# A change to a kernel

A Trainium2 kernel in raw Bass. Each change is traced through the code before it is run; then its result is given, and at the end why.

## The inputs

From the reference program:

~~~python
kernel_name = 'mk_vit_tower_cls_d2_tok_img1024_r4_108501'
~~~

The reference program's inputs, by name, type and shape:

~~~text
x: float32 [8, 1, 512, 256]
cls_tok: float32 [1, 1, 256]
L0_tok_w_qkv: float32 [768, 256]
L0_tok_b_qkv: float32 [768]
L0_tok_w_out: float32 [256, 256]
L0_tok_b_out: float32 [256]
L0_attn_W_alpha_w: float32 [256, 256]
L0_attn_W_alpha_b: float32 [256]
L0_attn_W_B_w: float32 [256, 256]
L0_attn_W_B_b: float32 [256]
L0_attn_W_C_w: float32 [256, 256]
L0_attn_W_C_b: float32 [256]
L0_attn_D_param: float32 [256]
L0_attn_ln_w: float32 [256]
L0_attn_ln_b: float32 [256]
L0_ffn_w1: float32 [1024, 256]
L0_ffn_conv_w: float32 [1024, 1, 3]
L0_ffn_conv_b: float32 [1024]
L0_ffn_w2: float32 [256, 1024]
L1_attn_W_in: float32 [1024, 256]
L1_attn_conv_w: float32 [512, 1, 4]
L1_attn_conv_b: float32 [512]
L1_attn_A_log: float32 [512, 16]
L1_attn_W_dt: float32 [512, 64]
L1_attn_b_dt: float32 [512]
L1_attn_W_B: float32 [16, 256]
L1_attn_W_C: float32 [16, 256]
L1_attn_W_out: float32 [256, 512]
L1_ffn_w_gate: float32 [1024, 256]
L1_ffn_w_up: float32 [1024, 256]
L1_ffn_w_down: float32 [256, 1024]
~~~

## The kernel

This version passes the check below. Parts that the changes do not touch are left out, as marked.

~~~python
from contextlib import ExitStack
import numpy as np
import concourse.bass as bass
from concourse import mybir
F32 = mybir.dt.float32
BF16 = mybir.dt.bfloat16
ALU = mybir.AluOpType
ACT = mybir.ActivationFunctionType
AX_X = mybir.AxisListType.X
B, S, D = 8, 512, 256
T = S + 1
P = 128
KT = D // P
H, HD = 16, 16
HG = 4
NG = H // HG
# ... lines 17 to 19 left out
DI, NS, DTR = 512, 16, 64
DT = DI // P
PAIR = 2
TURNS = B // PAIR
EPS = 1e-5
# ... lines 25 to 30 stand in the diff
KROWS = ROWS_MAX + 2
Q_PARTS = (0, 0, 1, 0, 1, 2)
# ... lines 33 to 44 left out
DVE_TILES = 5
POOL_F = (1, 2, 4, 5, 7)
# ... lines 47 to 54 stand in the diff
    return p * len(mine) + mine.index(c) + 1
Q_STEPS = (3, 3, 4, 5)
# ... lines 57 to 61 left out
BETWEEN = {4: (("T2", 1),), 8: (("I2", 1), ("S2", 1)), 16 + 12: (("T3", 0),), 16 + 14: (("I3", 0), ("S3", 0))}
TAIL_FILLS = [("mean4", 0), ("w0", 1), ("var4", 0), ("w1", 1), ("T2", 0), ("mean4", 1), ("I2", 0), ("S2", 0), ("var4", 1)]
for _n, _f in enumerate([(n, p) for p in range(PAIR) for n in GU_ORDER]):
# ... lines 65 to 70 stand in the diff
        for p in range(PAIR):
            order.extend((n, p) for n in names)
    def ln(q):
        each(f"mean{q}")
        each(f"var{q}")
    def quantiser(q):
        if q % 2:
            each(f"T{q}", f"I{q}", f"S{q}")
        else:
            each(f"T{q}")
            each(f"I{q}", f"S{q}")
    order.extend((n, 0) for n in QK_ORDER)
    for a, b in (QK_ORDER[:2], QK_ORDER[2:]):
# ... lines 84 to 95 stand in the diff
            order.append((f"v{(s - CONV_LAG) % HT}c", (s - CONV_LAG) // HT))
    quantiser(1)
# ... lines 98 to 117 left out
NGRP = PAIR * NG
HEADS = PAIR * H
LAG_ST, LAG_PV = 8, 10
# ... lines 121 to 126 stand in the diff
def shift_places():
    todo = [(h, t) for h in range(HEADS) for t in range(QT)]
# ... lines 129 to 147 left out
def plan_units():
    u = []
    for s in range(STEPS):
        for t in range(QT):
            if s < HEADS:
                u.append(("S", s, t))
            if t == M_TILE:
# ... lines 155 to 160 stand in the diff
def build(nc, x, w, scratch, out):
    with ExitStack() as ctx:
        def sb(name, shape, dt=F32):
            return ctx.enter_context(nc.sbuf_tensor(name, shape, dt))
        signals = []
        def signal(name):
            signals.append(ctx.enter_context(nc.semaphore(name)))
            return signals[-1]
# ... lines 169 to 171 left out
        wa = sb("wa", [P, KT, D]); wB = sb("wB", [P, KT, D]); wC = sb("wC", [P, KT, D])
# ... lines 173 to 190 left out
        mean_w = sb("mean_w", [P, P])
        eps = sb("eps", [P, 1]); eps_sq = sb("eps_sq", [P, 1])
# ... lines 193 to 195 left out
        hres = sb("hres", [P, PAIR, KT, T])
# ... lines 197 to 233 left out
        def big_un(p):
            o = p * 2 * W8
            return big[:, o:o + KT * T].rearrange("p (c t) -> p c t", c=KT)
        def big_sq(p):
            o = p * 2 * W8 + KT * T
            return big[:, o:o + KT * T].rearrange("p (c t) -> p c t", c=KT)
# ... lines 240 to 242 left out
        def mid2(p, n):
            o = p * 4 * DT * T + n * KT * T
            return mid[:, o:o + KT * T].rearrange("p (c t) -> p c t", c=KT)
        def mid1(p, n):
            o = p * 4 * DT * T + n * T
            return mid[:, o:o + T]
# ... lines 249 to 251 left out
        def mid_bf(p, n, c):
            o = p * 4 * DT * T + n * KT * T
            return mid[:, o:o + c * T // 2 + c % 2].bitcast(BF16)[:, 0:c * T].rearrange("p (c t) -> p c t", c=c)
# ... lines 255 to 281 left out
        psum = ctx.enter_context(nc.psum_tensor("psum", [P, 8 * BANK], F32))
        def slot(name, p, rows=P):
            s, _ = FILLS[name, p]
            o = s * 2 * BANK + BANK - SPLIT
            return psum[0:rows, o:o + T]
# ... lines 287 to 293 left out
        def unit(key):
            b = UNITS[key] % 3
            return psum[:, b * BANK:(b + 1) * BANK]
# ... lines 297 to 314 left out
        pe_done, act_done, dve_done, pool_done = (
            ctx.enter_context(nc.semaphore(f"{n}_done")) for n in ("pe", "act", "dve", "pool"))
# ... lines 317 to 336 left out
        unit_full = signal("unit_full")
        unit_free = signal("unit_free")
# ... lines 339 to 341 left out
        probs_ready = signal("probs_ready")
# ... lines 343 to 349 left out
        cls_ready = signal("cls_ready")
        ln_centered = signal("ln_centered")
# ... lines 352 to 357 stand in the diff
        l0_scanned = signal("l0_scanned")
        h1_part = signal("h1_part")
        h1_ready = signal("h1_ready")
# ... lines 361 to 377 left out
        h_ready = signal("h_ready")
# ... lines 379 to 438 left out
        def col(name, k=0):
            return vec[:, VEC[name] + k:VEC[name] + k + 1]
# ... lines 441 to 447 stand in the diff
            return PAIR * sum(Q_STEPS[:q]) + p * Q_STEPS[q] + n
        def q_inverse(q, p):
            return q_step(q, p, 4 if q == 3 else 2)
        readers = {}
# ... lines 452 to 460 stand in the diff
                readers[f"S{q}", p] = (rows_copied, 2 * q_of(q, p))
# ... lines 462 to 475 left out
            for c in range(DT):
                readers[f"x{c}", p] = (m_tap, 3 * (DT * p + c) + 3)
# ... lines 478 to 483 stand in the diff
            s, n = FILLS[name, p]
            eng.wait_ge(full[s], n + 1)
# ... lines 486 to 572 left out
        def _(pe):
            pe.wait_ge(setup_pool, SETUP_POOL)
            pe.wait_ge(qk_weights_in, 16 * n_qk)
            def turn_products(i):
# ... lines 577 to 584 left out
                def fill(name, p, products, rows=P):
                    slot_free(name, p)
                    o = slot(name, p, rows)
                    for a, b in ((0, SPLIT), (SPLIT, T)):
                        for n, (lhs, rhs) in enumerate(products):
                            mm = nc.tensor.matmul(o[:, a:b], lhs, rhs[:, a:b], start=(n == 0),
                                                  stop=(n == len(products) - 1))
                    mm.then_inc(full[FILLS[name, p][0]], 1)
                def keep_busy(o, n):
                    for _ in range(n):
                        nc.tensor.matmul(o, w1[:, 0, 0:P], w1[:, 0, 0:BANK], start=True, stop=True)
                def warm(name, p, n):
                    slot_free(name, p)
                    keep_busy(flat_slot(name, p), n)
                def convolve(p, c):
                    slot_free(f"v{c}c", p)
                    o, f = slot(f"v{c}c", p), padded(p, c)
                    for a, b in ((0, SPLIT), (SPLIT, T)):
# ... lines 603 to 625 stand in the diff
                        if q == 3:
                            pe.wait_ge(prod_max, (HT - 1) * (p + 1))
                        else:
                            pe.wait_ge(absmax_part, q_of(q, p))
                        slot_free(f"T{q}", p)
                        for c, (t0, n) in enumerate(CHUNKS):
                            mm = nc.tensor.transpose(chunk(f"T{q}", p, c)[0:n, :], mid1(p, 6)[:, t0:t0 + n], ident[:, :])
                        mm.then_inc(full[FILLS[f"T{q}", p][0]], 1)
                def token_rows(q, pairs=range(PAIR)):
                    for p in pairs:
                        if f"I{q}_{p}" in WARM:
                            warm(f"I{q}", p, WARM[f"I{q}_{p}"])
                        for name, which, step in (("I", 2, q_inverse(q, p)), ("S", 3, q_step(q, p, Q_STEPS[q]))):
                            pe.wait_ge(q_scale, step)
                            slot_free(f"{name}{q}", p)
                            o = slot(f"{name}{q}", p)
                            for c, (t0, n) in enumerate(CHUNKS):
                                mm = nc.tensor.matmul(o[:, t0:t0 + n], tok[0:n, p, which, c:c + 1].broadcast_to([n, P]),
                                                      ident[0:n, 0:n], start=True, stop=True)
                            mm.then_inc(full[FILLS[f"{name}{q}", p][0]], 1)
# ... lines 646 to 680 left out
                def unit_ready(key):
                    if UNITS[key] >= 3:
                        pe.wait_ge(unit_free, UNITS[key] - 2)
# ... lines 684 to 714 left out
                    mm = nc.tensor.matmul(unit(("O", p, c)), wo[:, g, c * P:(c + 1) * P], normed(NG * p + g),
                                          start=(g == 0), stop=(g == NG - 1))
                    if g == NG - 1:
                        mm.then_inc(unit_full, 1)
                for s in range(STEPS):
                    for t in range(QT):
# ... lines 721 to 727 left out
                        if t == M_TILE:
                            for m, (h0, n) in enumerate(MAX_GROUPS):
                                if s == h0 + n:
                                    unit_ready(("M", m))
                                    pe.wait_ge(unit_free, UNITS["S", s - 1, QT - 1] + 1)
                                    nc.tensor.transpose(unit(("M", m))[0:QT * n, 0:P], negmax[:, m % 2, 0:QT * n],
                                                        ident[:, :]).then_inc(unit_full, 1)
# ... lines 735 to 740 left out
                    if s in (O_STEP, O_STEP + 1):
                        unit_ready(("O", 0, s - O_STEP))
# ... lines 743 to 779 stand in the diff
                            pe.wait_ge(q_ready, q_of(0, p))
                        fill(f"f{c}", p, [(w1[:, k, c * P:(c + 1) * P], mid_bf(p, 1, 2)[:, k]) for k in range(KT)])
# ... lines 782 to 787 left out
                for p in range(PAIR):
# ... lines 789 to 798 stand in the diff
                    wt, c = (wx if name[0] == "x" else wz), int(name[1])
                    fill(name, p, [(wt[:, k, c * P:(c + 1) * P], big_un(p)[:, k]) for k in range(KT)])
# ... lines 801 to 807 stand in the diff
                    inputs(f"x{c}", 0)
# ... lines 809 to 813 left out
                for p in range(PAIR):
                    for q in range(QT):
                        o = PAIR * 32 + (QT * p + q) * NS
                        mm = nc.tensor.matmul(flat_slot("first", 0)[:, o:o + NS], bcp[:, p, 1 + q * P:1 + (q + 1) * P],
# ... lines 818 to 902 left out
                for n, c in enumerate(TAIL_ORDER):
# ... lines 904 to 907 left out
                    nc.tensor.matmul(y_psum[:, c], ident[:, :], st(1, PAIR * NS - 1)[:, c], start=False,
# ... lines 909 to 918 stand in the diff
                pe.wait_ge(scanned, DT * NS * PAIR)
                mean4(0)
                pe.wait_ge(c_copied, NS * PAIR)
# ... lines 922 to 933 stand in the diff
                            if part[0] == "T":
                                token_maxima(int(part[1]), (b,))
                            elif part[0] == "I":
                                token_rows(int(part[1]), (b,))
                        if n == 0:
                            pe.wait_ge(q_ready, q_of(2, p))
                        wt, c = (wg if name[0] == "G" else wu), int(name[1])
# ... lines 941 to 967 left out
        def _(act):
            def run(o, a, func, **kw):
                return nc.scalar.activation(o, a, func, **kw)
            def load_ln_exp():
                nc.scalar.preload_act_table_set("natural_log_exp_and_others")
# ... lines 973 to 985 left out
            def turn_functions():
                def copy_rows(q, pairs=range(PAIR)):
                    for p in pairs:
                        for n, name in enumerate(("I", "S")):
                            wait_full(act, f"{name}{q}", p)
                            run(mid1(p, 8 + n), slot(f"{name}{q}", p), ACT.Copy).then_inc(rows_copied, 1)
                def round_last(q, p):
                    o, y = mid_bf(p, 5, HT)[:, DVE_TILES:], big8(p, 0)[:, DVE_TILES:]
                    act.wait_ge(pool_scaled, PAIR * (q // 2) + p + 1)
# ... lines 995 to 1018 stand in the diff
                    run(parts[1][:, 1, c], qkf[:, 1, c], ACT.Copy).then_inc(qk_mid, 1)
                act.wait_ge(qk_low, 4)
                def exponentials(h, u):
# ... lines 1022 to 1027 left out
                    run(probs[:, h // HG % 2, h % HG, 2 * u:2 * u + 2], st_unit(v), ACT.Exp,
                        scale=HD ** -0.5).then_inc(probs_ready, 1)
# ... lines 1030 to 1034 left out
                def invert_sums(r):
# ... lines 1036 to 1038 left out
                    run(normed(r), normed(r), ACT.Exp, scale=-1.0).then_inc(l_inverse, 1)
                for s in range(LAG_ST, STEPS):
# ... lines 1041 to 1044 left out
                    for r in range(NGRP):
                        if s == V_LAST[r] and r < DVE_NORM:
# ... lines 1047 to 1074 stand in the diff
                        run(big8(p, 0)[:, c], slot(f"f{c}", p), ACT.Copy).then_inc(f_copied, 1)
                    p, c = divmod(s - 2, HT)
                    if 0 <= p < PAIR and c not in PE_CONV:
                        act.wait_ge(f_pool if c in POOL_F else f_dve, tile_count(POOL_F, p, c))
                        run(big8(p, 1)[:, c], big8(p, 0)[:, c], ACT.Identity, bias=col("cb", c),
                                     scale=col("cw", 3 * c + 1)).then_inc(f_mid, 1)
                    p, c = divmod(s - 5, HT)
                    if 0 <= p < PAIR and c in PE_CONV:
                        wait_full(act, f"v{c}c", p)
                        run(big8(p, 1)[:, c], slot(f"v{c}c", p), ACT.Silu, bias=col("cb", c)).then_inc(f_silu, 1)
                    elif 0 <= p < PAIR:
                        act.wait_ge(f_tap2, tile_count(PE_CONV, p, c))
                        run(big8(p, 1)[:, c], big8(p, 1)[:, c], ACT.Silu).then_inc(f_silu, 1)
                for p in range(PAIR):
# ... lines 1089 to 1095 stand in the diff
                        run(mid4(p, 2)[:, c], slot(f"d{c}", p), ACT.Identity, bias=col("bdt", c)).then_inc(sp_pre, 1)
                def absolute(p):
                    act.wait_ge(sp_pre, DT * (p + 1))
                    run(mid4(p, 3), mid4(p, 2), ACT.Abs).then_inc(sp_act, 1)
                def exponential(p):
                    act.wait_ge(sp_act, 3 * p + 1)
                    run(mid4(p, 3), mid4(p, 3), ACT.Exp, scale=-1.0).then_inc(sp_act, 1)
# ... lines 1103 to 1105 left out
                def first_tap(p, c):
                    wait_full(act, f"x{c}", p)
                    run(mid4(p, 0)[:, c], slot(f"x{c}", p), ACT.Identity, bias=col("mb", c),
                                  scale=col("mw", 4 * c + 3)).then_inc(m_tap0, 1)
# ... lines 1110 to 1168 left out
                for p in range(PAIR):
                    for n in range(NS):
                        k = NS * p + n
                        for c in range(DT):
# ... lines 1173 to 1195 left out
                            if c == 2 and n == 1:
                                act.wait_ge(dtx_full, p + 1)
# ... lines 1198 to 1216 stand in the diff
                        copy_rows(2, (1,))
# ... lines 1218 to 1220 left out
                    if s < PAIR * HT and c in POOL_G:
                        wait_full(act, f"G{c}", p)
                        run(big8(p, 0)[:, c], slot(f"G{c}", p), ACT.Copy).then_inc(g_copied, 1)
# ... lines 1224 to 1250 left out
        def _(dve):
# ... lines 1252 to 1254 left out
            def over_channels(row, tiles=KT):
                return row.unsqueeze(1).broadcast_to([P, tiles, T])
# ... lines 1257 to 1292 left out
            dve.wait_ge(setup_act, SETUP_ACT)
# ... lines 1294 to 1313 stand in the diff
                def half_max_of(p, n):
                    V.tensor_reduce(mid1(p, (6, 7)[n]), big8(p, 1)[:, 4 * n:4 * n + 4].rearrange("p c t -> p t c"), AX_X,
                                    ALU.max, apply_absolute_value=True).then_inc(half_max, 1)
                    if n:
                        dve.wait_ge(half_max, 2 * p + 2)
                        V.tensor_tensor(mid1(p, 6), mid1(p, 6), mid1(p, 7), ALU.max).then_inc(absmax_part, 1)
# ... lines 1320 to 1324 left out
                def scales(q, p):
# ... lines 1326 to 1351 left out
                def quantise(q, p, a, y, o):
                    dve.wait_ge(rows_copied, 2 * q_of(q, p) - 1)
                    V.tensor_tensor(y, a, over_channels(mid1(p, 8), KT), ALU.mult).then_inc(q_scaled, 1)
                    dve.wait_ge(q_scaled, q_of(q, p))
                    affine2(o, y, ROUND, ROUND, ALU.add, ALU.subtract).then_inc(q_ready, 1)
# ... lines 1357 to 1434 left out
                for s in range(STEPS):
# ... lines 1436 to 1456 left out
                    if s == O_STEP:
                        dve.wait_ge(stored, i * (16 * PAIR))
                        for p in range(PAIR):
                            V.tensor_copy(hres[:, p, :, 0], vec[:, VEC["cls"]:VEC["cls"] + 2]).then_inc(cls_ready, 1)
                    if s in (O_STEP, O_STEP + 1):
# ... lines 1462 to 1500 stand in the diff
                        wait_full(dve, f"f{c}", p)
                        V.tensor_tensor(big8(p, 0)[:, c], slot(f"f{c}", p), mid1(p, 9), ALU.mult).then_inc(f_dve, 1)
                    p, c = divmod(s - 2, HT)
                    if 0 <= p < PAIR and c not in PE_CONV:
                        hd, acc = big8(p, 0)[:, c], big8(p, 1)[:, c]
                        dve.wait_ge(f_mid, tile_count(PE_CONV, p, c))
                        V.scalar_tensor_tensor(out=acc[:, 1:T], in0=hd[:, 0:T - 1], scalar=col("cw", 3 * c),
                                                         in1=acc[:, 1:T], op0=ALU.mult, op1=ALU.add).then_inc(f_tap1, 1)
# ... lines 1509 to 1528 left out
                scales(1, 1)
                round_tiles(1, 0)
# ... lines 1531 to 1537 stand in the diff
                    wait_full(dve, "bc", p)
                    V.tensor_copy(dst, ps).then_inc(bc_split, 1)
                    dve.wait_ge(bc_split, 6 * p + 1)
                    V.tensor_tensor(r1, ps, dst, ALU.subtract).then_inc(bc_split, 1)
# ... lines 1542 to 1639 left out
                for k in range(PAIR * NS):
# ... lines 1641 to 1644 left out
                    for c in range(DT):
# ... lines 1646 to 1652 left out
                        V.tensor_tensor_scan(st(0, k)[:, c], decays(DT * k + c), bx, b0[:, p, n, c:c + 1],
                                             ALU.mult, ALU.add).then_inc(scanned, 1)
                        if k == 0 and c == 1:
                            spread(1)
# ... lines 1657 to 1682 stand in the diff
                    if s == AT_I2 + 1:
                        quantise(2, 1, mid2(1, 0), mid2(1, 2), mid_bf(1, 1, 2))
# ... lines 1685 to 1687 left out
                    if s < PAIR * HT and c not in POOL_G:
                        dve.wait_ge(rows_copied, 2 * q_of(2, p))
# ... lines 1690 to 1709 left out
        def _(pool):
            G = nc.gpsimd
# ... lines 1712 to 1825 left out
    wB, wC = a["L1_attn_W_B"], a["L1_attn_W_C"]
# ... lines 1827 to 1863 left out
~~~

## The check

Each version is built for the chip and then run in the instruction-level simulator with its race detector on. The run must end, and the outputs must be finite and agree with the reference within bounds. A version can fail by a data race, a semaphore race, a deadlock, NaN or inf, wrong values, a read of memory that it has not written, or a refusal by the build. The simulator fills memory that was never written with NaN and refuses most reads of bytes that still belong to an earlier tile.

## Change 1, to the kernel above

~~~diff
--- before.py
+++ after.py
@@ -25,6 +25,7 @@
 QMAX = 127.0
 ROUND = 1.5 * 2.0 ** 23
 SPLIT = T // 2 + 1
+HALVES = ((0, SPLIT), (SPLIT, T))
 CHUNKS = ((0, P), (P, P), (SPLIT, P), (SPLIT + P, P), (2 * P, 1))
 BANK = 512
 ROWS_MAX = 6 * HD
@@ -47,8 +48,7 @@
 POOL_G = (0, 2, 3, 5, 6)
 PE_CONV = (1, 2, 4, 7)
 CONV_LAG = 3
-WARM = {"affine": 20, "T0": 12, "I1_0": 10, "T1_1": 14, "I1_1": 6, "LN3": 8, "T2": 4, "T3_1": 14, "I3_1": 6}
-WARM_O = 4
+WARM = {"I1_0": 10, "T1_1": 14, "I1_1": 6, "LN3": 8, "T2": 4, "T3_1": 14, "I3_1": 6}
 WARM_END = 8
 def tile_count(shared, p, c):
     mine = [k for k in range(HT) if (k in shared) == (c in shared)]
@@ -65,6 +65,11 @@
     TAIL_FILLS.extend(BETWEEN.get(_n, ()))
     TAIL_FILLS.append(_f)
 AT_T2, AT_I2, AT_T3, AT_I3 = 2, 5, HT + 7, HT + 10
+LRU_ORDER = [("a0", 0), ("a1", 0), ("mean0", 1), ("u0", 0), ("u1", 0), ("var0", 1), ("c0", 0), ("c1", 0), ("a0", 1),
+             ("a1", 1), ("u0", 1), ("mean2", 0), ("u1", 1), ("var2", 0), ("c0", 1), ("c1", 1), ("T0", 0), ("I0", 0),
+             ("S0", 0), ("mean2", 1)]
+AMONG = {1: (("var2", 1),), 4: (("T0", 1),), 6: (("I0", 1), ("S0", 1))}
+AT_R2, AT_N2, AT_T0, AT_I0 = 2, 3, 5, 7
 def plan_fills():
     order = []
     def each(*names):
@@ -84,12 +89,10 @@
         order.extend((None, None, (a, 1), (b, 1)))
     for p in range(PAIR):
         order.extend((None, None, ("v0", p), ("v1", p)))
-    ln(0)
-    each("a0", "a1", "u0", "u1")
-    each("c0", "c1")
-    ln(2)
-    quantiser(0)
+    order.extend((None, None))
+    order.extend(LRU_ORDER)
     for s in range(PAIR * HT + CONV_LAG):
+        order.extend(AMONG.get(s, ()))
         if s < PAIR * HT:
             order.append((f"f{s % HT}", s // HT))
         if s >= CONV_LAG and (s - CONV_LAG) % HT in PE_CONV:
@@ -121,6 +124,7 @@
 M_TILE = 1
 STEPS = HEADS + 5
 O_STEP = LAG_PV + H + 3
+MEAN_STEP, SQUARE_STEP, VAR_STEP, RSTD_STEP, NORM_STEP, AFFINE_STEP = (O_STEP + n for n in (2, 3, 4, 5, 6, 7))
 MAX_GROUPS = [(HG * g, HG) for g in range(6)] + [(HEADS - 8 + 2 * g, 2) for g in range(4)]
 MAX_OF = {h: m for m, (h0, n) in enumerate(MAX_GROUPS) for h in range(h0, h0 + n)}
 DVE_NORM = 5
@@ -155,6 +159,10 @@
                 u.extend(("M", m) for m, (h0, n) in enumerate(MAX_GROUPS) if s == h0 + n)
         if s in (O_STEP, O_STEP + 1):
             u.append(("O", 0, s - O_STEP))
+        if s == MEAN_STEP:
+            u.extend(("mean", n) for n in range(2))
+        if s == VAR_STEP:
+            u.extend(("var", n) for n in range(2))
     u += [("O", 1, 0), ("O", 1, 1)]
     return u
 UNITS = {k: i for i, k in enumerate(plan_units())}
@@ -352,6 +360,8 @@
         ln_squared = signal("ln_squared")
         ln_rstd = signal("ln_rstd")
         ln_normed = signal("ln_normed")
+        squared0, rstd0, normed0 = ([signal(f"{n}{p}") for p in range(PAIR)] for n in ("squared0_", "rstd0_", "normed0_"))
+        centered0 = signal("centered0")
         affine = signal("affine")
         alpha_ready = signal("alpha_ready")
         u_ready = signal("u_ready")
@@ -441,7 +451,9 @@
         def q_of(q, p):
             return q * PAIR + p + 1
         def ln_of(q, p):
-            return q_of(max(q - 1, 0), p)
+            return q_of(q - 2, p)
+        def rstd_of(q, p, n):
+            return 2 * PAIR * (q - 2) + (PAIR * n + p + 1 if q == 3 else 2 * p + n + 1)
         numbers = [sig.num for sig in signals]
         signal_range = range(min(numbers), max(numbers) + 1)
         def q_step(q, p, n):
@@ -452,9 +464,9 @@
         for p in range(PAIR):
             for k, name in enumerate(QK_ORDER):
                 readers[name, p] = (qk_rest, 12 + k + 1 if p else 3 * k + 1)
-            for q in (0, 2, 3, 4):
+            for q in (2, 3, 4):
                 readers[f"mean{q}", p] = (ln_centered, ln_of(q, p))
-                readers[f"var{q}", p] = (ln_rstd, 2 * PAIR * max(q, 1) + (2 * p if q == 4 else p) + 1)
+                readers[f"var{q}", p] = (ln_rstd, rstd_of(q, p, 0))
             for q in range(4):
                 readers[f"T{q}", p] = (token_max, 2 * q_of(q, p))
                 readers[f"I{q}", p] = (rows_copied, 2 * q_of(q, p) - 1)
@@ -478,6 +490,8 @@
                 readers[f"z{c}", p] = (z_silu, DT * p + c + 1)
                 readers[f"d{c}", p] = (sp_pre, DT * p + c + 1)
             readers["bc", p] = (bc_split, 6 * p + 2)
+        readers["mean0", 1] = (centered0, 1)
+        readers["var0", 1] = (rstd0[1], 3)
         readers["first", 0] = (b_turned, 1)
         in_slot = {place: key for key, place in FILLS.items()}
         def wait_full(eng, name, p):
@@ -603,23 +617,22 @@
                         for k in range(3):
                             mm = nc.tensor.matmul(o[:, a:b], tap(c, k), f[:, a + k:b + k], start=(k == 0), stop=(k == 2))
                     mm.then_inc(full[FILLS[f"v{c}c", p][0]], 1)
-                def layer_norm(q, stream):
-                    for p in range(PAIR):
-                        if q == 2:
-                            pe.wait_ge(h1_ready, 2 * p + 2)
-                        elif q == 3:
-                            pe.wait_ge(h_ready, 2 * p + 2)
-                        else:
-                            pe.wait_ge(cls_ready, p + 1)
-                            pe.wait_ge(unit_free, UNITS["O", p, 1] + 1)
-                        fill(f"mean{q}", p, [(mean_w[:, :], stream(p)[:, k]) for k in range(KT)])
-                    for p in range(PAIR):
-                        pe.wait_ge(ln_squared, ln_of(q, p))
-                        sq = big_sq(p) if q == 3 else mid2(p, 2)
-                        fill(f"var{q}", p, [(mean_w[:, :], sq[:, k]) for k in range(KT)])
+                def mean(q, p):
+                    fill(f"mean{q}", p, [(mean_w[:, :], hres[:, p, k]) for k in range(KT)])
+                def variance(q, p):
+                    pe.wait_ge(*((squared0[1], 1) if q == 0 else (ln_squared, ln_of(q, p))))
+                    sq = big_sq(p) if q == 3 else mid2(p, 2)
+                    fill(f"var{q}", p, [(mean_w[:, :], sq[:, k]) for k in range(KT)])
+                def halves(key, stream):
+                    for n, (a, b) in enumerate(HALVES):
+                        unit_ready((key, n))
+                        for k in range(KT):
+                            mm = nc.tensor.matmul(unit((key, n))[:, 0:b - a], mean_w[:, :], stream[:, k, a:b],
+                                                  start=(k == 0), stop=(k == KT - 1))
+                        mm.then_inc(unit_full, 1)
                 def token_maxima(q, pairs=range(PAIR)):
                     for p in pairs:
-                        if q % 2 == 0 and p == 0:
+                        if q == 2 and p == 0:
                             warm(f"T{q}", p, WARM[f"T{q}"])
                         elif q % 2 and p == 1:
                             warm(f"T{q}", p, WARM[f"T{q}_1"])
@@ -743,37 +756,65 @@
                         pe.wait_ge(o_normed, NG)
                         for g in range(NG):
                             project_group(0, s - O_STEP, g)
+                    if s == MEAN_STEP:
+                        pe.wait_ge(cls_ready, 1)
+                        pe.wait_ge(unit_free, UNITS["O", 0, 1] + 1)
+                        halves("mean", hres[:, 0])
+                    if s == VAR_STEP:
+                        pe.wait_ge(squared0[0], 1)
+                        halves("var", mid2(0, 1))
                 for c in range(KT):
                     unit_ready(("O", 1, c))
                 pe.wait_ge(unit_free, UNITS["O", 1, 0])
-                spare = (UNITS["O", 1, 1] + 1) % 3
+                def recurrence_inputs(name, wt, p):
+                    for c in range(KT):
+                        recurrence_input(f"{name}{c}", wt, p)
+                def recurrence_input(name, wt, p):
+                    c = int(name[1])
+                    fill(name, p, [(wt[:, k, c * P:(c + 1) * P], mid2(p, 1)[:, k]) for k in range(KT)])
+                def recurrence_outputs(p):
+                    pe.wait_ge(l0_scanned, p + 1)
+                    for c in range(KT):
+                        fill(f"c{c}", p, [(wC[:, k, c * P:(c + 1) * P], mid2(p, 5)[:, k]) for k in range(KT)])
                 for g in range(NG):
                     if g == 1:
                         for place in VALUES[STEPS - 1]:
                             values(*place)
                     if g == NG - 1:
-                        keep_busy(psum[:, spare * BANK:(spare + 1) * BANK], WARM_O)
+                        pe.wait_ge(probs_ready, 2 * HG * NGRP)
+                        pe.wait_ge(affine, KT)
+                        recurrence_inputs("a", wa, 0)
                     pe.wait_ge(o_normed, NG + g + 1)
                     for c in range(KT):
                         project_group(1, c, g)
                 pe.wait_ge(unit_free, len(UNITS))
                 pe.wait_ge(probs_ready, 2 * HG * NGRP)
                 pe.wait_ge(o_copied, NGRP)
-                layer_norm(0, lambda p: hres[:, p])
-                warm("a0", 0, WARM["affine"])
-                for p in range(PAIR):
-                    pe.wait_ge(affine, 2 * p + 2)
-                    for name, wt in (("a", wa), ("u", wB)):
-                        for c in range(KT):
-                            fill(f"{name}{c}", p, [(wt[:, k, c * P:(c + 1) * P], mid2(p, 1)[:, k]) for k in range(KT)])
-                for p in range(PAIR):
-                    pe.wait_ge(l0_scanned, p + 1)
-                    for c in range(KT):
-                        fill(f"c{c}", p, [(wC[:, k, c * P:(c + 1) * P], mid2(p, 5)[:, k]) for k in range(KT)])
-                layer_norm(2, lambda p: hres[:, p])
-                token_maxima(0)
-                token_rows(0)
+                pe.wait_ge(cls_ready, PAIR)
+                mean(0, 1)
+                recurrence_inputs("u", wB, 0)
+                variance(0, 1)
+                recurrence_outputs(0)
+                pe.wait_ge(affine, 2 * KT)
+                recurrence_inputs("a", wa, 1)
+                recurrence_input("u0", wB, 1)
+                pe.wait_ge(h1_ready, KT)
+                mean(2, 0)
+                recurrence_input("u1", wB, 1)
+                variance(2, 0)
+                recurrence_outputs(1)
+                token_maxima(0, (0,))
+                token_rows(0, (0,))
+                pe.wait_ge(h1_ready, 2 * KT)
+                mean(2, 1)
                 for s in range(PAIR * HT + CONV_LAG):
+                    for part, b in AMONG.get(s, ()):
+                        if part[0] == "v":
+                            variance(2, b)
+                        elif part[0] == "T":
+                            token_maxima(0, (b,))
+                        elif part[0] == "I":
+                            token_rows(0, (b,))
                     p, c = divmod(s, HT)
                     if p < PAIR:
                         if c == 0:
@@ -789,10 +830,14 @@
                     token_maxima(1, (p,))
                     token_rows(1, (p,))
                 down_project(0, "g", w2)
-                layer_norm(3, lambda p: hres[:, p])
+                for p in range(PAIR):
+                    pe.wait_ge(h_ready, 2 * p + 2)
+                    mean(3, p)
+                for p in range(PAIR):
+                    variance(3, p)
                 warm("d0", 0, WARM["LN3"])
                 def step_products(p):
-                    pe.wait_ge(ln_normed, q_of(3, p))
+                    pe.wait_ge(ln_normed, ln_of(3, p))
                     for c in range(DT):
                         fill(f"d{c}", p, [(wdt[:, c * P:(c + 1) * P], big_un(p)[:, 0])])
                 def inputs(name, p):
@@ -801,7 +846,7 @@
                 step_products(0)
                 for p in range(PAIR):
                     if p:
-                        pe.wait_ge(ln_normed, q_of(3, p))
+                        pe.wait_ge(ln_normed, ln_of(3, p))
                     fill("bc", p, [(wbc[:, k], big_un(p)[:, k]) for k in range(KT)], rows=96)
                 step_products(1)
                 for c in range(DT):
@@ -909,10 +954,7 @@
                                      stop=True).then_inc(y_tail, 1)
                 def mean4(p):
                     pe.wait_ge(h3_ready, 3 * p + 3)
-                    fill("mean4", p, [(mean_w[:, :], hres[:, p, k]) for k in range(KT)])
-                def variance4(p):
-                    pe.wait_ge(ln_squared, ln_of(4, p))
-                    fill("var4", p, [(mean_w[:, :], mid2(p, 2)[:, k]) for k in range(KT)])
+                    mean(4, p)
                 def project_last(c):
                     slot_free(f"w{c}", 1)
                     project(flat_slot(f"w{c}", 1), 1, c).then_inc(full[FILLS[f"w{c}", 1][0]], 1)
@@ -922,12 +964,12 @@
                 pe.wait_ge(tail_dve, DT - TAIL_DVE)
                 pe.wait_ge(gated, PAIR * DT)
                 project_last(0)
-                variance4(0)
+                variance(4, 0)
                 project_last(1)
                 token_maxima(2, (0,))
                 mean4(1)
                 token_rows(2, (0,))
-                variance4(1)
+                variance(4, 1)
                 for p in range(PAIR):
                     for n, name in enumerate(GU_ORDER):
                         for part, b in BETWEEN.get(2 * HT * p + n, ()):
@@ -995,24 +1037,48 @@
                     run(y, y, ACT.Identity, bias=round_bias[:, 0:1]).then_inc(q_lifted, 1)
                     act.wait_ge(q_lifted, PAIR * (q // 2) + p + 1)
                     run(o, y, ACT.Identity, bias=round_bias[:, 1:2]).then_inc(q_ready, 1)
-                def layer_norm(q):
-                    for p in range(PAIR):
-                        act.wait_ge(ln_centered, ln_of(q, p))
-                        xc = big_un(p) if q == 3 else mid2(p, 0)
-                        sq = big_sq(p) if q == 3 else mid2(p, 2)
-                        run(sq, xc, ACT.Square).then_inc(ln_squared, 1)
-                    if q == 0:
-                        rstd(0, "var0", 14, scale=1.0 + EPS, bias=eps_sq[:, 0:1])
-                        rstd(1, "var0", 15, bias=eps[:, 0:1])
-                    else:
-                        rstd(q, f"var{q}", 14, bias=eps[:, 0:1])
-                def rstd(n, name, row, **kw):
-                    for p in range(PAIR):
-                        wait_full(act, name, p)
-                        run(mid1(p, row), slot(name, p), ACT.Ln, **kw).then_inc(ln_rstd, 1)
-                    for p in range(PAIR):
-                        act.wait_ge(ln_rstd, 2 * PAIR * n + p + 1)
-                        run(mid1(p, row), mid1(p, row), ACT.Exp, scale=-0.5).then_inc(ln_rstd, 1)
+                def squares(q, p):
+                    act.wait_ge(ln_centered, ln_of(q, p))
+                    xc = big_un(p) if q == 3 else mid2(p, 0)
+                    sq = big_sq(p) if q == 3 else mid2(p, 2)
+                    run(sq, xc, ACT.Square).then_inc(ln_squared, 1)
+                def log_variance(q, p):
+                    wait_full(act, f"var{q}", p)
+                    run(mid1(p, 14), slot(f"var{q}", p), ACT.Ln, bias=eps[:, 0:1]).then_inc(ln_rstd, 1)
+                def inverse_root(q, p):
+                    act.wait_ge(ln_rstd, rstd_of(q, p, 0))
+                    run(mid1(p, 14), mid1(p, 14), ACT.Exp, scale=-0.5).then_inc(ln_rstd, 1)
+                def both_roots_first():
+                    one, two = mid1(0, 4), mid1(0, 5)
+                    for n, (a, b) in enumerate(HALVES):
+                        act.wait_ge(unit_full, UNITS["var", n] + 1)
+                        o = unit(("var", n))[:, 0:b - a]
+                        run(one[:, a:b], o, ACT.Ln, scale=1.0 + EPS, bias=eps_sq[:, 0:1]).then_inc(rstd0[0], 1)
+                        run(two[:, a:b], o, ACT.Ln, bias=eps[:, 0:1]).then_inc(unit_free, 1)
+                    act.wait_ge(rstd0[0], 2)
+                    run(one, one, ACT.Exp, scale=-0.5).then_inc(rstd0[0], 1)
+                    act.wait_ge(unit_free, UNITS["var", 1] + 1)
+                    run(two, two, ACT.Exp, scale=-0.5).then_inc(rstd0[0], 1)
+                def both_roots_second():
+                    wait_full(act, "var0", 1)
+                    for n, kw in enumerate((dict(scale=1.0 + EPS, bias=eps_sq[:, 0:1]), dict(bias=eps[:, 0:1]))):
+                        row = mid1(1, 14 + n)
+                        run(row, slot("var0", 1), ACT.Ln, **kw).then_inc(rstd0[1], 1)
+                        act.wait_ge(rstd0[1], 2 * n + 1)
+                        run(row, row, ACT.Exp, scale=-0.5).then_inc(rstd0[1], 1)
+                def affine_part(p):
+                    act.wait_ge(normed0[p], 1)
+                    for c in range(KT):
+                        run(mid2(p, 1)[:, c], mid2(p, 1)[:, c], ACT.Identity, bias=col("lnb", c),
+                            scale=col("lnw", c)).then_inc(affine, 1)
+                def gates(p):
+                    for c in range(KT):
+                        wait_full(act, f"a{c}", p)
+                        run(mid2(p, 3)[:, c, 1:T], slot(f"a{c}", p)[:, 1:T], ACT.Sigmoid, bias=col("ba", c)).then_inc(
+                            alpha_ready, 1)
+                def gate_input(p, c):
+                    wait_full(act, f"u{c}", p)
+                    run(mid2(p, 4)[:, c], slot(f"u{c}", p), ACT.Identity, bias=col("bB", c)).then_inc(u_ready, 1)
                 copy_high(1)
                 for k, c in enumerate(QK_PLACE):
                     act.wait_ge(qk_rest, 12 + k + 1)
@@ -1047,28 +1113,41 @@
                             copy_outputs(r)
                         if s == V_LAST[r] + 1:
                             invert_sums(r)
+                    if s == SQUARE_STEP:
+                        act.wait_ge(unit_free, UNITS["mean", 1] + 1)
+                        run(mid2(0, 1), mid2(0, 0), ACT.Square).then_inc(squared0[0], 1)
+                    if s == RSTD_STEP:
+                        both_roots_first()
+                    if s == AFFINE_STEP:
+                        affine_part(0)
                 invert_sums(NGRP - 1)
-                layer_norm(0)
                 nc.scalar.preload_act_table(ACT.Sigmoid)
-                for p in range(PAIR):
-                    act.wait_ge(ln_normed, q_of(0, p))
-                    for c in range(KT):
-                        run(mid2(p, 1)[:, c], mid2(p, 1)[:, c], ACT.Identity, bias=col("lnb", c),
-                                      scale=col("lnw", c)).then_inc(affine, 1)
                 act.wait_ge(pads, 4)
-                for p in range(PAIR):
-                    for c in range(KT):
-                        wait_full(act, f"a{c}", p)
-                        run(mid2(p, 3)[:, c, 1:T], slot(f"a{c}", p)[:, 1:T], ACT.Sigmoid, bias=col("ba", c)).then_inc(
-                            alpha_ready, 1)
-                    for c in range(KT):
-                        wait_full(act, f"u{c}", p)
-                        run(mid2(p, 4)[:, c], slot(f"u{c}", p), ACT.Identity, bias=col("bB", c)).then_inc(u_ready, 1)
+                gates(0)
                 load_ln_exp()
-                layer_norm(2)
-                nc.scalar.preload_act_table(ACT.Silu)
-                copy_rows(0)
+                act.wait_ge(centered0, 1)
+                run(mid2(1, 2), mid2(1, 0), ACT.Square).then_inc(squared0[1], 1)
+                for c in range(KT):
+                    gate_input(0, c)
+                both_roots_second()
+                nc.scalar.preload_act_table(ACT.Sigmoid)
+                affine_part(1)
+                gates(1)
+                load_ln_exp()
+                gate_input(1, 0)
+                squares(2, 0)
+                gate_input(1, 1)
+                log_variance(2, 0)
+                inverse_root(2, 0)
+                copy_rows(0, (0,))
+                squares(2, 1)
                 for s in range(PAIR * HT + 5):
+                    if s == AT_R2:
+                        log_variance(2, 1)
+                        inverse_root(2, 1)
+                        nc.scalar.preload_act_table(ACT.Silu)
+                    if s == AT_I0:
+                        copy_rows(0, (1,))
                     p, c = divmod(s, HT)
                     if s < PAIR * HT and c in POOL_F:
                         wait_full(act, f"f{c}", p)
@@ -1089,7 +1168,12 @@
                     copy_rows(1, (p,))
                     round_last(1, p)
                 load_ln_exp()
-                layer_norm(3)
+                for p in range(PAIR):
+                    squares(3, p)
+                for p in range(PAIR):
+                    log_variance(3, p)
+                for p in range(PAIR):
+                    inverse_root(3, p)
                 def step_inputs(p):
                     for c in range(DT):
                         wait_full(act, f"d{c}", p)
@@ -1198,19 +1282,13 @@
                                 run(dtx_t(p), c_parts, ACT.Copy).then_inc(dtx_turned, 1)
                         if by_pe(k + 1):
                             make_diagonal(k + 1)
-                def squares4(p):
-                    act.wait_ge(ln_centered, ln_of(4, p))
-                    run(mid2(p, 2), mid2(p, 0), ACT.Square).then_inc(ln_squared, 1)
-                def rstd4(p):
-                    wait_full(act, "var4", p)
-                    run(mid1(p, 14), slot("var4", p), ACT.Ln, bias=eps[:, 0:1]).then_inc(ln_rstd, 1)
-                    act.wait_ge(ln_rstd, 8 * PAIR + 2 * p + 1)
-                    run(mid1(p, 14), mid1(p, 14), ACT.Exp, scale=-0.5).then_inc(ln_rstd, 1)
-                squares4(0)
-                rstd4(0)
-                squares4(1)
+                squares(4, 0)
+                log_variance(4, 0)
+                inverse_root(4, 0)
+                squares(4, 1)
                 copy_rows(2, (0,))
-                rstd4(1)
+                log_variance(4, 1)
+                inverse_root(4, 1)
                 nc.scalar.preload_act_table(ACT.Silu)
                 for s in range(PAIR * HT + 5):
                     if s == AT_I2:
@@ -1294,20 +1372,27 @@
             with dve.Fori(0, TURNS) as i:
                 dve.wait_ge(turn_start, i + 1)
                 dve.nop(nofuse=True)
-                def layer_norm(q, stream):
-                    xc = [big_un(p) if q == 3 else mid2(p, 0) for p in range(PAIR)]
-                    for p in range(PAIR):
-                        wait_full(dve, f"mean{q}", p)
-                        V.tensor_tensor(xc[p], stream(p), over_channels(slot(f"mean{q}", p)),
-                                        ALU.subtract).then_inc(ln_centered, 1)
-                    for p in range(PAIR):
-                        dve.wait_ge(ln_rstd, 2 * PAIR * q + PAIR + p + 1)
-                        o = mid2(p, 1) if q == 0 else xc[p]
-                        V.tensor_tensor(o, xc[p], over_channels(mid1(p, 14)), ALU.mult).then_inc(ln_normed, 1)
-                    if q == 0:
-                        for p in range(PAIR):
-                            dve.wait_ge(ln_rstd, 3 * PAIR + p + 1)
-                            V.tensor_tensor(xc[p], xc[p], over_channels(mid1(p, 15)), ALU.mult).then_inc(ln_normed, 1)
+                def centre(q, p):
+                    wait_full(dve, f"mean{q}", p)
+                    V.tensor_tensor(big_un(p) if q == 3 else mid2(p, 0), hres[:, p], over_channels(slot(f"mean{q}", p)),
+                                    ALU.subtract).then_inc(centered0 if q == 0 else ln_centered, 1)
+                def normalise_norm(q, p):
+                    dve.wait_ge(ln_rstd, rstd_of(q, p, 1))
+                    xc = big_un(p) if q == 3 else mid2(p, 0)
+                    V.tensor_tensor(xc, xc, over_channels(mid1(p, 14)), ALU.mult).then_inc(ln_normed, 1)
+                def normalise_first(p):
+                    dve.wait_ge(rstd0[p], 2 if p else 3)
+                    V.tensor_tensor(mid2(p, 1), mid2(p, 0), over_channels(mid1(p, 14 if p else 4)), ALU.mult).then_inc(
+                        normed0[p], 1)
+                    dve.wait_ge(rstd0[p], 4)
+                    V.tensor_tensor(mid2(p, 0), mid2(p, 0), over_channels(mid1(p, 15 if p else 5)), ALU.mult).then_inc(
+                        normed0[p], 1)
+                def centre_halves():
+                    for n, (a, b) in enumerate(HALVES):
+                        dve.wait_ge(unit_full, UNITS["mean", n] + 1)
+                        V.tensor_tensor(mid2(0, 0)[:, :, a:b], hres[:, 0, :, a:b],
+                                        unit(("mean", n))[:, 0:b - a].unsqueeze(1).broadcast_to([P, KT, b - a]),
+                                        ALU.subtract).then_inc(unit_free, 1)
                 def absmax(q, p, a):
                     V.tensor_reduce(mid1(p, 6), a.rearrange("p c t -> p t c"), AX_X, ALU.max,
                                     apply_absolute_value=True).then_inc(absmax_part, 1)
@@ -1462,39 +1547,54 @@
                         c = s - O_STEP
                         dve.wait_ge(unit_full, UNITS["O", 0, c] + 1)
                         affine2(hres[:, 0, c, 1:T], unit(("O", 0, c)), col("bo", c), None, ALU.add).then_inc(unit_free, 1)
+                    if s == MEAN_STEP:
+                        centre_halves()
+                    if s == NORM_STEP:
+                        normalise_first(0)
                 for r in range(DVE_NORM, NGRP):
                     if V_LAST[r] + 2 >= STEPS:
                         normalise(r)
                 for c in range(KT):
                     dve.wait_ge(unit_full, UNITS["O", 1, c] + 1)
                     affine2(hres[:, 1, c, 1:T], unit(("O", 1, c)), col("bo", c), None, ALU.add).then_inc(unit_free, 1)
-                layer_norm(0, lambda p: hres[:, p])
-                for p in range(PAIR):
+                def recurrence(p):
                     dve.wait_ge(alpha_ready, 2 * p + 2)
                     dve.wait_ge(u_ready, 2 * p + 2)
                     V.tensor_tensor_scan(
                         mid2(p, 5).rearrange("p c t -> p (c t)"), mid2(p, 3).rearrange("p c t -> p (c t)"),
                         mid2(p, 4).rearrange("p c t -> p (c t)"), 0.0, ALU.mult, ALU.add).then_inc(l0_scanned, 1)
-                for p in range(PAIR):
+                def add_recurrence(p):
+                    dve.wait_ge(normed0[p], 2)
                     for c in range(KT):
                         wait_full(dve, f"c{c}", p)
                         V.scalar_tensor_tensor(out=hres[:, p, c], in0=slot(f"c{c}", p), scalar=col("bC", c),
-                                                          in1=hres[:, p, c], op0=ALU.add, op1=ALU.add).then_inc(
-                                                              h1_part, 1)
+                                               in1=hres[:, p, c], op0=ALU.add, op1=ALU.add).then_inc(h1_part, 1)
                     for c in range(KT):
                         dve.wait_ge(h1_part, 2 * p + c + 1)
                         V.scalar_tensor_tensor(out=hres[:, p, c], in0=mid2(p, 0)[:, c], scalar=col("Dp", c),
-                                                           in1=hres[:, p, c], op0=ALU.mult, op1=ALU.add).then_inc(
-                                                               h1_ready, 1)
-                layer_norm(2, lambda p: hres[:, p])
-                for p in range(PAIR):
-                    dve.wait_ge(ln_normed, q_of(2, p))
-                    absmax(0, p, mid2(p, 0))
-                for p in range(PAIR):
-                    scales(0, p)
-                for p in range(PAIR):
-                    quantise(0, p, mid2(p, 0), mid2(p, 2), mid_bf(p, 1, 2))
+                                               in1=hres[:, p, c], op0=ALU.mult, op1=ALU.add).then_inc(h1_ready, 1)
+                def norm_maxima(q, p):
+                    normalise_norm(q, p)
+                    dve.wait_ge(ln_normed, ln_of(q, p))
+                    absmax(0 if q == 2 else 2, p, mid2(p, 0))
+                centre(0, 1)
+                recurrence(0)
+                normalise_first(1)
+                add_recurrence(0)
+                centre(2, 0)
+                recurrence(1)
+                norm_maxima(2, 0)
+                scales(0, 0)
+                add_recurrence(1)
+                quantise(0, 0, mid2(0, 0), mid2(0, 2), mid_bf(0, 1, 2))
+                centre(2, 1)
                 for s in range(PAIR * HT + 4):
+                    if s == AT_N2:
+                        norm_maxima(2, 1)
+                    if s == AT_T0:
+                        scales(0, 1)
+                    if s == AT_I0:
+                        quantise(0, 1, mid2(1, 0), mid2(1, 2), mid_bf(1, 1, 2))
                     p, c = divmod(s, HT)
                     if s < PAIR * HT and c not in POOL_F:
                         dve.wait_ge(rows_copied, 2 * q_of(0, p))
@@ -1531,7 +1631,10 @@
                 scale_tiles(1, 1)
                 round_tiles(1, 1)
                 add_ffn(0, "g")
-                layer_norm(3, lambda p: hres[:, p])
+                for p in range(PAIR):
+                    centre(3, p)
+                for p in range(PAIR):
+                    normalise_norm(3, p)
                 def split_bc(p):
                     ps, dst = slot("bc", p, 96), bcp[:, p, 0:T]
                     r1, r2 = big_sq(p)[0:96, 0], big_sq(p)[0:96, 1]
@@ -1657,26 +1760,17 @@
                         if k == NS + 1:
                             gate(c)
                 finish_scan()
-                def centre4(p):
-                    wait_full(dve, "mean4", p)
-                    V.tensor_tensor(mid2(p, 0), hres[:, p], over_channels(slot("mean4", p)), ALU.subtract).then_inc(
-                        ln_centered, 1)
-                def normalise4(p):
-                    dve.wait_ge(ln_rstd, 8 * PAIR + 2 * p + 2)
-                    V.tensor_tensor(mid2(p, 0), mid2(p, 0), over_channels(mid1(p, 14)), ALU.mult).then_inc(ln_normed, 1)
-                    dve.wait_ge(ln_normed, q_of(4, p))
-                    absmax(2, p, mid2(p, 0))
-                centre4(0)
+                centre(4, 0)
                 add_first(1)
                 wait_full(dve, "w0", 1)
                 add_output(1, 0, flat_slot("w0", 1))
-                normalise4(0)
+                norm_maxima(4, 0)
                 wait_full(dve, "w1", 1)
                 add_output(1, 1, flat_slot("w1", 1))
                 scales(2, 0)
-                centre4(1)
+                centre(4, 1)
                 quantise(2, 0, mid2(0, 0), mid2(0, 2), mid_bf(0, 1, 2))
-                normalise4(1)
+                norm_maxima(4, 1)
                 for s in range(PAIR * HT + 6):
                     if s == AT_T2:
                         scales(2, 1)
~~~

### Trace

1. The hunks in order.
- Constants: `HALVES` = (0,257),(257,513). `WARM` loses "affine" and "T0", and `WARM_O` goes.
- Plan: `LRU_ORDER` (20 fills), `AMONG` {1: var2, 4: T0, 6: I0 and S0, all for p=1}, and `AT_R2, AT_N2, AT_T0, AT_I0` = 2, 3, 5, 7. `plan_fills` places them.
- Units: steps MEAN 31, SQUARE 32, VAR 33, RSTD 34, NORM 35, AFFINE 36, with two "mean" and two "var" units in banks 0 to 2.
- Semaphores: `squared0`, `rstd0`, `normed0` (two each) and `centered0`. `ln_of` is renumbered, `rstd_of` is added, and the readers are renumbered.
- PE: `mean`, `variance` and `halves`, the interleaved recurrence, and the `AMONG` dispatch.
- ACT: split norm functions, early roots in `mid1(0, 4)` and `mid1(0, 5)`, and `AT_R2`/`AT_I0` in the f loop.
- DVE: `centre`, `normalise_*`, `recurrence`, and `AT_N2`/`AT_T0`/`AT_I0` in the f loop.

2. Are the norm counts right? `ln_of` gives 1,2 for q=2, 3,4 for q=3 and 5,6 for q=4. `ln_centered`, `ln_squared` and `ln_normed` now rise only for those norms. `ln_rstd` for q=2 goes Ln 1, Exp 2, Ln 3, Exp 4, and `rstd_of(2,p,n)` = 2p+n+1 agrees. For q=3 the Ln pair gives 5,6 and the Exp pair 7,8. `4 + 2n + p + 1` gives 5,6 and 7,8. For q=4 it gives 9 to 12. Closed.

3. Are the first-norm counts right? `both_roots_first` raises `rstd0[0]` to 1 and 2 by the Ln halves, then 3 and 4 by Exp. DVE waits 3, then 4. `both_roots_second` gives Ln 1, Exp 2, Ln 3, Exp 4. DVE waits 2, then 4. The slot's last reader is increment 3, which is what `readers["var0", 1] = (rstd0[1], 3)` says. Closed.

4. Do the early rows overlap? `mid1(0,4)` and `mid1(0,5)` are the rows of `mid2(0,2)`, while the squares sit in `mid2(0,1)`, rows 2 and 3. `normalise_first(0)` overwrites `mid2(0,1)` only after `rstd0[0]` reaches 3, which follows ACT's wait on `unit_full` for both var halves, so PE has read the squares. Whether attention still uses these rows at step 31 rests on omitted lines.

5. Does `unit_free` keep its order? With mean0 = a, the tail is mean0, mean1, the last M (a+2), var0 (a+3), var1 (a+4), O1_0, O1_1. ACT frees the var units and DVE the means. If DVE frees the last M, the wait for O1_0 (a+3) could be met by var0 in its place unless something orders M first. The lines that read M and those that place the late scores are left out. This stays open as a possible fault.

6. Are the early a0 and a1 fills safe in PSUM? Before them stand 4 + 8 + 8 = 20 entries (QK, the two QK pairs with their Nones, and the values), then two Nones. `slot()` uses `s * 2 * BANK`, so eight banks make four slots, and the None padding shows that places are dealt round-robin. a0 and a1 fall in slots 2 and 3, banks 4 to 7. The units use banks 0 to 2. PE waits for all `probs_ready` first. mean0 of p=1 takes slot 0 after `unit_free` is complete. The printed lines close this, except for the output accumulator's unseen bank.

7. Does the PE order equal the plan? PE issues a0 a1 | mean0,1 | u0 u1 | var0,1 | c0 c1 | a0 a1 u0 of p=1 | mean2,0 | u1 | var2,0 | c0 c1 | T0 I0 S0 | mean2,1. That is `LRU_ORDER`. In the f loop the `AMONG` parts come before f in both places. Closed.

8. Does each fill in the f loop find its slot released? `order` holds 42 entries before f0, so f0 takes slot 2. By hand for p=0, with `PE_CONV` = (1,2,4,7) and a lag of 3:
- s=0: f0 slot 2
- s=1: var2,1 slot 3; f1 slot 0
- s=2: f2 slot 1
- s=3: f3 slot 2
- s=4: T0,1 slot 3; f4 slot 0; v1c slot 1
- s=5: f5 slot 2; v2c slot 3
- s=6: I0,1 slot 0; S0,1 slot 1; f6 slot 2
- s=7: f7 slot 3; v4c slot 0

9. The first inserts. var2,1 needs `ln_squared` 2, which ACT gives before its loop. T0,1 follows var2,1 in slot 3, and its Ln runs at ACT s=2. T0,1 needs the DVE maxima of s=3, which need `ln_rstd` 4 from ACT s=2. v2c follows T0,1, released by `scales(0, 1)` at DVE s=5. I0,1 follows f4, copied at ACT s=4. S0,1 follows v1c, read at ACT s=6. All close.

10. f7 of p=0 follows v2c in slot 3. Who reads v2c, and when? ACT does, under `p, c = divmod(s - 5, HT)`, `wait_full(act, f"v{c}c", p)`, with c=2 at s=7. In that same trip, earlier in ACT's stream, stands `if s < PAIR * HT and c in POOL_F: wait_full(act, f"f{c}", p)`. At s=7 c is 7, and `POOL_F = (1, 2, 4, 5, 7)` contains it. So ACT waits for f7 before it reads v2c, while PE's `slot_free("f7", 0)` waits for v2c's read before it writes f7.

11. Can anything break that ring? The v2c read exists only on ACT, and no other engine can signal it. `copy_rows(0, (1,))` at ACT s=7 comes first and completes, since I0 and S0 are filled at PE s=6. ACT then stops at f7. The Trainium skill's PSUM page calls the ScalarE queue strict FIFO, and the wait sits ahead of the Silu in program order.

12. Is this a misreading that the old plan would share? There the 46 entries before f0 also put f0 in slot 2, but with no inserts the run is f4 2, v1c 3, f5 0, v2c 1, f6 2, f7 3. f7 followed v1c, read at ACT s=6, one trip earlier. The inserted I0 and S0 lie between v2c and f7 and shift the predecessor from v1c to v2c. The passing code had no ring, so the difference is real. For p=1 at s=15 no insert intervenes, and f7 again follows v1c.

13. Do later places shift? The old plan had 26 entries where the new one has 2 + 20 + 4 = 26, so fills after the f loop keep their slots.

14. Weighing. The ring of step 10 holds on every schedule in the first turn: PE waits for v2c's reader, and ACT waits for f7. It rests on round-robin slots, which the padding supports although the assigning lines are left out. The `unit_free` ordering of step 5 comes earlier in time but is only possible. The forecast is a deadlock at f7 of the first image.

Verdict before the run: it deadlocks (chance of passing: 10 in 100).

### Result

The version deadlocked.

~~~text
DeadlockException: Deadlock detected!
simulate(): machine quiescent with 27 timeline(s) still parked — deadlock:
  core 0 I-1390: parked on SemWait { wait: SyncWait { sync_type: semaphore, id: 184, ant_name: Some("f_silu"), wait_mode: sem_ge_imm, wait_value: Some(3), wait_reg: None }, receive_overhead_ns: 29 }
  core 0 I-239: parked on SemWait { wait: SyncWait { sync_type: semaphore, id: 177, ant_name: Some("q_ready"), wait_mode: sem_ge_imm, wait_value: Some(8), wait_reg: None }, receive_overhead_ns: 0 }
  core 0 I-5278: parked on SemWait { wait: SyncWait { sync_type: semaphore, id: 122, ant_name: Some("slot3_full"), wait_mode: sem_ge_imm, wait_value: Some(14), wait_reg: None }, receive_overhead_ns: 8 }
[cut]
~~~

## Trying a fix

Step 10 found it: `f_silu` 3 is PE's wait, I-1390, for v2c's reader; `slot3_full` 14 is ACT's wait, I-5278, for f7. The message is cut. I0 and S0 must stand before v2c; delaying them to step 8 would ring v4c with f1.

~~~diff
--- before.py
+++ after.py
@@ -69,6 +69,6 @@
              ("a1", 1), ("u0", 1), ("mean2", 0), ("u1", 1), ("var2", 0), ("c0", 1), ("c1", 1), ("T0", 0), ("I0", 0),
              ("S0", 0), ("mean2", 1)]
-AMONG = {1: (("var2", 1),), 4: (("T0", 1),), 6: (("I0", 1), ("S0", 1))}
-AT_R2, AT_N2, AT_T0, AT_I0 = 2, 3, 5, 7
+AMONG = {1: (("var2", 1),), 4: (("T0", 1),), 5: (("I0", 1), ("S0", 1))}
+AT_R2, AT_N2, AT_T0, AT_I0 = 2, 3, 4, 7
 def plan_fills():
     order = []
~~~

In the first image v2c now follows v1c, f6 follows I0 and f7 follows S0, all released before ACT waits for f7. From v4c on, every place is unchanged. `scales(0, 1)` moves to DVE step 4, and I0 and S0 need nothing filled after T0. The risk is a left-out wait that ties an earlier step to f5 or f6, or a later fault that the deadlock hid; both seem less likely than a pass. Chance of passing: 75 in 100.

The patched version passed the check.

The pass confirms that the ring is gone and shows no other fault; the patched version was not run on a chip. It cures the ring. `f6` now waits for ACT's copy of `I0` at s=7. No run tested `AT_T0` 4 alone. "`I0` and `S0` must stand before v2c" is too strong: by slot count, `I0` between `f6` and `f7` and `S0` after `v4c` also open this ring. That needs `token_rows` split and `AT_I0` moved to 8, for `v4c` then follows `v2c`, and at 7 ACT would wait for `S0` before it reads `v2c`. It was not run. That the parked waits are PE's and ACT's is read from the code.

## Why change 1 failed

A rotating slot's next fill must not be one that the reader of the fill before it awaits earlier in its own program order. Nor may that reader await there any fill that PE issues after it, since PE waits for the slot in its own program order. The rule comes from the code: `slot_free` on PE's side, and ACT's `POOL_F` wait ahead of its `divmod(s - 5, HT)` read. Before the change, nothing stood between `v2c` and `f7` but `f6`.

A chip would hang too (not run): these are real semaphore waits, and the Trainium skill's debugging page names unsatisfiable waits as a cause of hangs.

The trace in hindsight. The forecast was right. Steps 8, 10 and 12 decided it and hold. Recounted: 20 + 2 + 20 = 42 entries before `f0`, so `v2c` is entry 51 and `f7` entry 55; 55 = 4 × 13 + 3 makes `f7` its slot's fourteenth fill. Round-robin placement was inferred, since the assigning lines are left out; the message's counts agree with it. The `unit_free` doubt of step 5 and the row doubt of step 4 rested on left-out lines. The patched version has the same unit and row lines, so its pass clears both for the simulator only.

To carry over. When fills are inserted into a rotating slot plan, recompute every later fill's predecessor in its slot, and check that the consumer engine reads that predecessor before it waits, in program order, for the new fill or for any fill that the producer issues after it.
